# A change to a kernel

A Trainium2 kernel in raw Bass. Each change is traced through the code before it is run; then its result is given, and at the end why.

## The inputs

The reference program's inputs, by name, type and shape:

~~~text
x: float32 [128, 32, 256]
ctx_1024: float32 [128, 257, 256]
L0_xattn_Wq: float32 [256, 256]
L0_xattn_bq: float32 [256]
L0_xattn_Wk: float32 [256, 256]
L0_xattn_bk: float32 [256]
L0_xattn_Wv: float32 [256, 256]
L0_xattn_bv: float32 [256]
L0_attn_Wq: float32 [128, 256]
L0_attn_bq: float32 [128]
L0_attn_Wk: float32 [128, 256]
L0_attn_bk: float32 [128]
L0_attn_Wv: float32 [128, 256]
L0_attn_bv: float32 [128]
L0_attn_Wo: float32 [256, 128]
L0_attn_bo: float32 [256]
L0_ffn_w1: float32 [1024, 256]
L0_ffn_w2: float32 [256, 1024]
L1_xattn_wq: float32 [16, 16, 16]
L1_xattn_bq: float32 [16, 16]
L1_xattn_wk: float32 [16, 16, 16]
L1_xattn_bk: float32 [16, 16]
L1_xattn_wv: float32 [16, 16, 16]
L1_xattn_bv: float32 [16, 16]
L1_xattn_wo: float32 [256, 256]
L1_xattn_bo: float32 [256]
L1_attn_Wq: float32 [256, 256]
L1_attn_bq: float32 [256]
L1_attn_Wk: float32 [256, 256]
L1_attn_bk: float32 [256]
L1_attn_Wv: float32 [256, 256]
L1_attn_bv: float32 [256]
L1_ffn_router_w: float32 [8, 256]
L1_ffn_w1: float32 [8, 256, 1024]
L1_ffn_w2: float32 [8, 1024, 256]
~~~

## The kernel

This version passes the check below. Parts that the changes do not touch are left out, as marked.

~~~python
from contextlib import ExitStack
import numpy as np
import concourse.bass as bass
from concourse import mybir
F32 = mybir.dt.float32
BF16 = mybir.dt.bfloat16
U32 = mybir.dt.uint32
I32 = mybir.dt.int32
ALU = mybir.AluOpType
ACT = mybir.ActivationFunctionType
AX = mybir.AxisListType.X
P = 128
# ... lines 13 to 44 left out
    def at(self, r, k):
        return r * self.per + k
def most_blocks(tokens):
    return (tokens * TOPK + EXP * (P - 1)) // P
def build(nc, t_in, out):
    tiles = t_in["x"].shape[0]
# ... lines 51 to 58 left out
    with top:
# ... lines 60 to 67 left out
        const, at = {}, 0
# ... lines 69 to 73 left out
        zero = keep("zero", [P, D])
# ... lines 75 to 85 left out
        with main:
            loop = main.enter_context(ExitStack())
            closing = stack_phase(nc, first, t_in, const, logits, ps, constants, consts_loaded, zero, contexts, w2, w2_in, table, table_in, tab_i, places, places_in, rt,
# ... lines 89 to 103 left out
    def at(self, tile, name):
        return tile * len(self.names) + self.names.index(name) + 1
# ... lines 106 to 116 left out
def W(eng, s, t, k):
    eng.wait_ge(s.handle, s.at(t, k))
class Routing:
    def __init__(self, sb, sem, tiles):
        self.tiles = tiles
# ... lines 122 to 152 left out
def count_on_tensor(nc, pe, r, const, g, b, total):
    mm = nc.tensor.matmul
# ... lines 155 to 157 left out
    if total:
        mm(b[:, P:P + TOPK * EXP], const["ones"][:], r.run[:, n, :], start=True, stop=True).then_inc(r.total_ps, 1)
    mm(b[:, 0:n * TOPK * EXP], const["before"][:], r.hot_f[:, 0:n, :].rearrange("p t e -> p (t e)"), start=True, stop=False)
    mm(b[:, 0:n * TOPK * EXP], const["ones"][:], r.run[:, 0:n, :].rearrange("p t e -> p (t e)"), start=False, stop=True).then_inc(r.where_ps, 1)
# ... lines 162 to 385 left out
def stack_phase(nc, first, t_in, const, logits, ps, constants, consts_loaded, zero, contexts, w2, w2_in, table, table_in, tab_i, places, places_in, rt,
# ... lines 387 to 416 left out
    def small(part, name, width=1):
        return sb(f"{part}_{name}", [P, width])
# ... lines 419 to 444 left out
    x1, x2 = [[sb(f"{n}_{q}", [P, D]) for q in (0, 1)] for n in ("x1", "x2")]
    xb3_both, x5_both, xn5_both = [sb(n, [P, 2, D]) for n in ("x3_bias", "x5", "x5_norm")]
    xb3, x5, xn5 = [[both[:, q, :] for q in (0, 1)] for both in (xb3_both, x5_both, xn5_both)]
# ... lines 448 to 500 left out
    dve_s = {n: Steps(sem("vector_" + n), v) for n, v in {
# ... lines 502 to 506 left out
        "self1": ["q", "masked", "max", "turned", "probsT", "inv", "x5"],
# ... lines 508 to 518 left out
    v1_ps, o1_ok = unit_sig("x1_values_in_psum"), unit_sig("x1_last_key_added")
# ... lines 520 to 535 left out
    def bank(n):
        return ps[:, n, :]
    B = {"ff_hidden_T": 6, "ro_logits": 4, "s0_scores": 5, "c0_scores": 7, "V0": 5, "ff_down": 6, "rw": 7, "c0_probs_T": 5, "s0_values":
         4, "s0_out": 4, "q1_norm_T": 7, "c0_values": 5, "V1": 6, "q1_q": 7, "s1_norm_T": 4, "c0_att_T": 5, "ro_norm_T": 6, "c0_out": 5, "ff_in_T": 7,
         "s1_q": 4, "ff_up0": 6, "ff_up1": 7, "V2": 6, "V3": 5, "s1_v_scores": 7, "c0_norm_T": 6, "s0_norm_T": 5, "c0_q": 6,
         "s0_qkv": 5, "s1_values": 7, "s1_out": 4}
    def W(eng, s, r, k):
        eng.wait_ge(s.handle, s.at(r, k))
# ... lines 544 to 559 left out
    def at(t, step, *unit):
        name = step.__name__
        left = CLOSING.get(name, int(name in ("unit_own", "unit_inverse", "unit_scaled", "unit_turned") and unit[0] >= 2))
        if 0 <= t < tiles - left:
            step(t, *unit)
    SLOTS = range(-AHEAD, tiles + BEHIND)
    def tensor_steps(pe):
        mm = nc.tensor.matmul
        tr = nc.tensor.transpose
        def product(out, pairs):
            for n, (a, b) in enumerate(pairs):
                t = mm(out, a, b, start=n == 0, stop=n == len(pairs) - 1)
# ... lines 572 to 576 left out
        def route_counts(t):
            g = group_at(t, 2)
            if g is not None:
                W_bank(pe, (t + 4, (act_s["cross0"], "probs")), (t - 1, (dve_s["self1"], "x5")), (t - 2, (dve_s["self1"], "x5")))
                count_on_tensor(nc, pe, rt, const, g, bank(B["rw"]), g == IN_FIRST - 1)
            if t == TABLE_AT:
                W_bank(pe, (t + 4, (act_s["cross0"], "probs")), (t - 1, (dve_s["self1"], "x5")), (t - 2, (dve_s["self1"], "x5")))
# ... lines 584 to 604 left out
        def s1_v_scores(t):
            W(pe, dve_s["self1"], t, "q")
            W_counts(t)
            W_bank(pe, (t + 3, (act_s["ffn"], "gelu1")), (t + 2, (act_s["query1"], "q")), (t - 1, (dve_s["self1"], "x5")))
            product(bank(B["s1_v_scores"])[:, 0:D], [(xnT["self1"][:, k, :], full["a1_Wv"][:, k, :]) for k in range(H)])
            for k in range(H):
                for b in range(NB):
                    i = mm(bank(B["s1_v_scores"])[b * S:(b + 1) * S, D:D + S], q1T[:, k, b * S:(b + 1) * S], xnT["self1"][:, k, b * S:(b + 1) * S], start=k == 0, stop=k == H - 1)
            i.then_inc(pe_s["self1"].handle, 1)
        def s1_values(t):
            W(pe, dve_s["self1"], t, "probsT")
            mm(bank(B["s1_values"])[:, 0:D], probT["self1"][:, 0, :], val["self1"][:], start=True, stop=True).then_inc(pe_s["self1"].handle, 1)
        def ro_norm_T(t):
            W(pe, norm_s["router"], t, "norm")
            W_bank(pe, (t + 3, (o1_ok, 2)), (t + 2, (o1_ok, 3)), (t - 1, (act_s["router"], "normT")))
# ... lines 620 to 627 left out
    def vector_steps(dve):
# ... lines 629 to 644 left out
        def unit_own(t, u):
# ... lines 646 to 650 left out
            v_.tensor_tensor(own[q][:], bank(B[f"V{u}"])[:, 0:OWN1], lastv[q][:], ALU.add).then_inc(o1_ok.handle, 1)
        def unit_inverse(t, u):
            before = unit_before(t, u, 2)
            W(dve, o1_ok, t, u + 1)
# ... lines 655 to 683 left out
        def s1_x5(t):
# ... lines 685 to 689 left out
            v_.scalar_tensor_tensor(x5[q][:], bank(B["s1_values"])[:, 0:D], rinv["self1"][:], xb["self1"][:], ALU.mult, ALU.add).then_inc(dve_s["self1"].handle, 1)
        def ro_moments(t):
            W(dve, dve_s["self1"], t, "x5")
            moments("router", t, x5[t % 2][:])
        def ro_norm(t):
            dve.wait_ge(n_saved[t % 2], (t - t % 2) * 8 + 16)
            normalise("router", t, x5[t % 2][:], xn5[t % 2][:])
# ... lines 697 to 715 left out
    def gpsimd_steps(pool):
# ... lines 717 to 726 left out
        def s1_bias(t):
            W(pool, dve_s["self1_in"], t, "x")
            W_if(pool, t - 1, dve_s["self1"], "x5")
# ... lines 730 to 732 left out
        def unit_scaled(t, u):
# ... lines 734 to 737 left out
            W(pool, o1_ok, t, u + 1)
# ... lines 739 to 741 left out
    def sync_steps(sp):
        def save_x(t):
            W(sp, dve_s["self1"], t, "x5")
            sp.dma_start(out[t], x5[t % 2][:]).then_inc(x_saved[t % 2], 16)
# ... lines 746 to 748 left out
        def load_w2(t):
            W(sp, o1_ok, t, NB)
# ... lines 751 to 757 left out
    with nc.Block() as block:
        @block.sync
        def _(sp):
# ... lines 761 to 780 left out
            def next_batch(t, b):
                if t + RING < tiles:
                    W(sp, o1_ok, t, b + 1)
# ... lines 784 to 823 left out
            sp.dma_start(out[tiles], zero[:]).then_inc(zeroed, 16)
            sp.dma_start(xnorm[tiles], zero[:]).then_inc(zeroed, 16)
# ... lines 826 to 834 left out
        def _(pe):
            mm = nc.tensor.matmul
            tr = nc.tensor.transpose
            pe.wait_ge(zero_ok, 1)
            def keep_busy(n):
                for _ in range(n):
                    mm(ps[:, 3, 0:D], zero[:, 0:P], zero[:], start=True, stop=True)
            keep_busy(10)
            pe.wait_ge(fold_in, 48)
            for h in range(H):
                for k in range(H):
                    mm(ps[:, h, 0:D], setup_w["x0_Wq_T"][:, k, h * P:(h + 1) * P], setup_w["x0_Wk_T"][:, k, :], start=k == 0, stop=k == H - 1)
            for h in range(H):
                for k in range(H):
                    t = mm(ps[:, 5, h:h + 1], setup_w["x0_Wk_T"][:, k, h * P:(h + 1) * P], cols["x0_bq"][:, k:k + 1], start=k == 0, stop=k == H - 1)
# ... lines 850 to 853 left out
            def setup_scales():
                pe.wait_ge(su_q, 3)
                mm(ps[:, 2, 2 * D - 2:2 * D], const["ones"][:], fw_abs[:], start=True, stop=True).then_inc(su_mm, 1)
            def setup_folds():
                pe.wait_ge(setup_in, 16 * NS)
                for h in range(H):
                    for k in range(H):
                        mm(ps[:, h, D:2 * D], setup_w["a1_Wq_T"][:, k, h * P:(h + 1) * P], setup_w["a1_Wk_T"][:, k, :], start=k == 0, stop=k == H - 1)
                for h in range(H):
                    mm(ps[:, 2, h * P:(h + 1) * P], bd["x1_wq"][:, h, :], bd["x1_wk"][:, h, :], start=True, stop=True)
                for j in (0, 1):
                    for h in range(H):
                        mm(ps[h * HS:(h + 1) * HS, 3, j * D:(j + 1) * D], bd["x1_wv"][:, h, j * OWN:(j + 1) * OWN], setup_w["x1_woT"][:, h, :], start=True, stop=True)
                for h in range(H):
                    mm(ps[:, 0, h:1 + h], bd["x1_wk"][:, h, :], cols["x1_bq"][:, h:h + 1], start=True, stop=True)
                for h in range(H):
                    for k in range(H):
                        mm(ps[:, 0, 8 + h:9 + h], setup_w["a1_Wk_T"][:, k, h * P:(h + 1) * P], cols["a1_bq"][:, k:k + 1], start=k == 0, stop=k == H - 1)
                pe.wait_ge(su_cp, 1)
                for k in range(H):
                    t = mm(ps[:, 1, 0:D], bv_rep[:, k, :], setup_w["x1_woT"][:, k, :], start=k == 0, stop=k == H - 1)
                t.then_inc(su_mm, 1)
            product, product_in_halves, route_counts, W_counts, s1_out, s1_norm_T, s1_q, s1_v_scores, s1_values, ro_norm_T, ro_logits = tensor_steps(pe)
            def c0_norm_T(t):
                W(pe, norm_s["cross0"], t, "norm")
                W_bank(pe, (t - 4, (o1_ok, 3)), (t - 2, (act_s["ffn"], "gelu0")), (t - 1, (act_s["cross0"], "q")))
# ... lines 880 to 882 left out
            def c0_q(t):
# ... lines 884 to 886 left out
                for h in range(H):
                    i = product(bank(B["c0_q"])[:, h * P:(h + 1) * P], [(x0_A[:, k, h * P:(h + 1) * P], xnT["cross0"][:, k, :]) for k in range(H)])
                i.then_inc(pe_s["cross0"].handle, 1)
            def c0_scores(t):
# ... lines 891 to 895 left out
                W_bank(pe, (t - 5, (dve_s["self1"], "x5")), (t - 2, (act_s["ffn"], "gelu1")), (t - 1, (act_s["cross0"], "probs")))
                pe.wait_ge(c_in[m], (t - m) // RING * C_IN + C_FIRST)
                for k in range(H):
                    for b in range(NB):
                        i = mm(bank(B["c0_scores"])[b * S:(b + 1) * S, 0:KEYS], qT["cross0"][:, k, b * S:(b + 1) * S], cT[m][:, b, k, :], start=k == 0, stop=k == H - 1)
# ... lines 901 to 903 left out
            def c0_probs_T(t):
# ... lines 905 to 907 left out
                W_bank(pe, (t - 3, (o1_ok, 1)), (t - 1, (dve_s["self0"], "masked")))
# ... lines 909 to 911 left out
            def c0_values(t):
# ... lines 913 to 915 left out
                for k in range(KT):
                    for b in range(NB):
                        i = mm(bank(B["c0_values"])[b * S:(b + 1) * S, 0:D], probT["cross0"][:, k, b * S:(b + 1) * S], cn_heads[t % RING][:, b, k, :, 0:DH], start=k == 0, stop=k == KT - 1)
# ... lines 919 to 933 left out
            def s0_norm_T(t):
                W(pe, norm_s["self0"], t, "norm")
                W_bank(pe, (t - 3, (o1_ok, 4)))
# ... lines 937 to 939 left out
            def s0_qkv(t):
# ... lines 941 to 943 left out
                b = bank(B["s0_qkv"])
# ... lines 945 to 947 left out
            def s0_scores(t):
                W(pe, act_s["self0"], t, "qkv")
                for b in range(NB):
                    i = mm(bank(B["s0_scores"])[b * S:(b + 1) * S, 0:S], qT["self0"][:, 0, b * S:(b + 1) * S], kT[:, 0, b * S:(b + 1) * S], start=True, stop=True)
                i.then_inc(pe_s["self0"].handle, 1)
            def s0_values(t):
                W(pe, dve_s["self0"], t, "probsT")
                W_bank(pe, (t - 6, (dve_s["router"], "logits")), (t - 3, (dve_s["self1_in"], "x")), (t - 1, (dve_s["self0"], "x")))
                mm(bank(B["s0_values"])[:, 0:P], val["self0"][:, 0:HD], probT["self0"][:, 0, :], start=True, stop=True).then_inc(pe_s["self0"].handle, 1)
            def s0_out(t):
                W(pe, act_s["self0"], t, "attT")
                mm(bank(B["s0_out"])[:, 0:D], attT["self0"][:, 0, :], a0_woT[:], start=True, stop=True).then_inc(pe_s["self0"].handle, 1)
            def ff_in_T(t):
                W(pe, dve_s["ffn_in"], t, "quant")
                W_counts(t - 3)
                W_bank(pe, (t - 1, (act_s["query1"], "q")), (t + 1, (act_s["cross0"], "probs")))
                dst = bank(B["ff_in_T"]).bitcast(BF16)
                for h in range(H):
                    i = tr(dst[:, h * P:(h + 1) * P], xq[:, h * P:(h + 1) * P], identb[:])
                i.then_inc(pe_s["ffn_in"].handle, 1)
            def ff_up0(t):
                if t == 0:
                    pe.wait_ge(su_q, SU_Q)
                W(pe, act_s["ffn_in"], t, "inT")
                W_bank(pe, (t - 5, (act_s["router"], "normT")), (t - 2, (o1_ok, 2)), (t - 1, (dve_s["ffn"], "x")), (t + 1, (act_s["cross0"], "q")))
                product(bank(B["ff_up0"]), [(xqT[:, k, :], fw[0][:, k, 0:FF // 2]) for k in range(H)]).then_inc(pe_s["ffn"].handle, 1)
            def ff_up1(t):
                product(bank(B["ff_up1"]), [(xqT[:, k, :], fw[0][:, k, FF // 2:FF]) for k in range(H)]).then_inc(pe_s["ffn"].handle, 1)
            def ff_hidden_T(t):
                W(pe, dve_s["ffn"], t, "quant")
                W_bank(pe, (t + 2, (act_s["cross0"], "q")), (t - 2, (o1_ok, 3)))
                dst = bank(B["ff_hidden_T"]).bitcast(BF16)
                for k in range(FK):
                    i = tr(dst[:, k * P:(k + 1) * P], hq[:, k * P:(k + 1) * P], identb[:])
                i.then_inc(pe_s["ffn"].handle, 1)
            def ff_down(t):
                W(pe, act_s["ffn"], t, "hiddenT")
                product(bank(B["ff_down"])[:, 0:D], [(hqT[:, k, :], fw[1][:, k, :]) for k in range(FK)]).then_inc(pe_s["ffn"].handle, 1)
            def q1_norm_T(t):
                W(pe, norm_s["query1"], t, "norm")
                W_counts(t - 2)
                W_bank(pe, (t + 2, (act_s["cross0"], "probs")), (t - 3, (dve_s["self1"], "x5")))
                for h in range(H):
                    i = tr(bank(B["q1_norm_T"])[:, h * P:(h + 1) * P], xn["query1"][:, h * P:(h + 1) * P], ident[:])
                i.then_inc(pe_s["query1"].handle, 1)
            def q1_q(t):
                if t == 0:
                    pe.wait_ge(su_cp, SU_CP)
                W(pe, act_s["query1"], t, "normT")
                for h in range(H):
                    i = mm(bank(B["q1_q"])[:, h * P:(h + 1) * P], x1_B[:, h, :], xnT["query1"][:, h, :], start=True, stop=True)
                i.then_inc(pe_s["query1"].handle, 1)
            def unit_scores(t, u):
                if u == 0:
                    W(pe, blocks_s, t, "blocks")
                last = unit_before(t, u, 1)
                W_if(pe, last[0], t1_ok, 2 * last[1] + 2)
                for r in range(RG):
                    for h in range(H):
                        i = mm(ps[h * HS:(h + 1) * HS, r, 0:KEYS], qblk[t % 2][r * GD:(r + 1) * GD, h, u, :, :].rearrange("p e q -> p (e q)"),
                               cT[t % RING][r * GD:(r + 1) * GD, u, h, :], start=True, stop=True)
                i.then_inc(s1_ps.handle, 1)
            def unit_probs_T(t, u, j):
                W(pe, e1_ok, t, RG * u + 2 * j + 2)
                for r in (2 * j, 2 * j + 1):
                    for n in range(KT):
                        i = tr(ps[:, r, n * P:(n + 1) * P], p1[u % 2][:, r, n * P:(n + 1) * P], ident[:])
                i.then_inc(t1_ps.handle, 1)
            def values_of(t, u, b):
                W(pe, t1_ok, t, 2 * u + 2)
                for r in range(RG):
                    for n in range(KT):
                        for head in range(H * HG):
                            column = head // HG * (P // DH) + r * HG + head % HG
                            rows_of = slice(head * S, (head + 1) * S)
                            i = mm(b[rows_of, r * DH1:(r + 1) * DH1], p1T[u % 2][:, r, n, rows_of], cn_heads[t % RING][:, u, n, column, :], start=n == 0, stop=n == KT - 1)
                i.then_inc(v1_ps.handle, 1)
            def unit_values(t, u):
                if u == 0:
                    W_bank(pe, (t + 2, (dve_s["self0"], "masked")), (t - 1, (o1_ok, 4)))
                if u == 1:
                    W_bank(pe, (t + 1, (dve_s["ffn"], "x")), (t - 1, (o1_ok, 3)))
                if u == 2:
                    W_bank(pe, (t + 2, (act_s["ffn"], "gelu0")), (t - 3, (act_s["router"], "normT")))
# ... lines 1032 to 1037 stand in the diff
                at(s - 4, ro_logits)
# ... lines 1039 to 1055 stand in the diff
                at(s + 3, c0_att_T)
                at(s - 3, ro_norm_T)
                at(s, unit_probs_T, 3, 0)
                at(s, unit_probs_T, 3, 1)
                at(s + 3, c0_out)
                at(s + 2, ff_in_T)
                at(s - 1, s1_q)
                at(s + 2, ff_up0)
# ... lines 1064 to 1078 stand in the diff
            for s in SLOTS:
                slot(s)
        @block.scalar
        def _(act):
            A = nc.scalar.activation
            nc.scalar.dma_start(fw_raw[0].rearrange("p (h f) -> p h f", h=H), t_in["f1"].rearrange("(h p) f -> p h f", p=P)).then_inc(fw_in, 16)
            nc.scalar.dma_start(fw_raw[1].rearrange("p (k d) -> p k d", k=FK), t_in["f2"].rearrange("(k p) d -> p k d", p=P)).then_inc(fw_in, 16)
            for n in COLS:
                nc.scalar.dma_start(cols[n][:], t_in[n]).then_inc(setup_in, 16)
            for n in SETUP[2:]:
                nc.scalar.dma_start(setup_w[n], t_in[n].rearrange("(h p) d -> p h d", p=P)).then_inc(setup_in, 16)
            for n, buf in bd.items():
                nc.scalar.dma_start(buf, t_in[n]).then_inc(setup_in, 16)
            act.wait_ge(su_first, FIRST)
            def c0_norm_T(t):
                W(act, pe_s["cross0"], t, "normT")
                A(xnT["cross0"][:], halves(bank(B["c0_norm_T"])), ACT.Copy).then_inc(act_s["cross0"].handle, 1)
            def c0_q(t):
                W(act, pe_s["cross0"], t, "q")
                for h in range(H):
                    i = A(qT["cross0"][:, h, :], halves(bank(B["c0_q"]))[:, h, :], ACT.Identity, bias=x0_c[:, h:h + 1])
                i.then_inc(act_s["cross0"].handle, 1)
            def c0_probs(t):
                W(act, dve_s["cross0"], t, "max")
                A(prob["cross0"][:], bank(B["c0_scores"])[:, 0:KEYS], ACT.Exp, bias=nmax["cross0"][:], accum_out=rsum["cross0"][:]).then_inc(act_s["cross0"].handle, 1)
            def c0_probs_T(t):
                W(act, pe_s["cross0"], t, "probsT")
                A(probT["cross0"][:], halves(bank(B["c0_probs_T"])), ACT.Copy).then_inc(act_s["cross0"].handle, 1)
            def c0_att_T(t):
                W(act, pe_s["cross0"], t, "attT")
                A(attT["cross0"][:], halves(bank(B["c0_att_T"])), ACT.Copy).then_inc(act_s["cross0"].handle, 1)
            def s0_norm_T(t):
                W(act, pe_s["self0"], t, "normT")
                A(xnT["self0"][:], halves(bank(B["s0_norm_T"])), ACT.Copy).then_inc(act_s["self0"].handle, 1)
            def s0_qkv(t):
                if t == 0:
                    act.wait_ge(wload, 16 * NW)
                W(act, pe_s["self0"], t, "qkv")
                b = bank(B["s0_qkv"])
                A(qT["self0"][:, 0, :], b[:, 0:P], ACT.Identity, bias=a0_col["a0_bq"][:])
                A(kT[:, 0, :], b[:, P:2 * P], ACT.Identity, bias=a0_col["a0_bk"][:])
                A(val["self0"][:, 0:HD], b[:, 2 * P:3 * P], ACT.Copy).then_inc(act_s["self0"].handle, 1)
            def s0_probs(t):
                W(act, dve_s["self0"], t, "max")
                A(prob["self0"][:], masked["self0"][:], ACT.Exp, bias=nmax["self0"][:], accum_out=rsum["self0"][:]).then_inc(act_s["self0"].handle, 1)
            def s0_values(t):
                W(act, pe_s["self0"], t, "values")
                A(attT["self0"][:, 0, :], bank(B["s0_values"])[:, 0:P], ACT.Identity, bias=a0_col["a0_bv"][:]).then_inc(act_s["self0"].handle, 1)
            def ff_in_T(t):
                W(act, pe_s["ffn_in"], t, "inT")
                A(xqT[:].rearrange("p h t -> p (h t)"), bank(B["ff_in_T"]).bitcast(BF16)[:, 0:H * P], ACT.Copy).then_inc(act_s["ffn_in"].handle, 1)
            def ff_gelu0(t):
                W(act, pe_s["ffn"], t, "up0")
                W(act, dve_s["ffn_in"], t, "dequant")
                A(hid[:, 0:FF // 2], bank(B["ff_up0"]), ACT.Gelu, scale=dq[:, 0:1]).then_inc(act_s["ffn"].handle, 1)
            def ff_gelu1(t):
                W(act, pe_s["ffn"], t, "up1")
                A(hid[:, FF // 2:FF], bank(B["ff_up1"]), ACT.Gelu, scale=dq[:, 0:1]).then_inc(act_s["ffn"].handle, 1)
            def exp_table(t):
                A(exp_ready[:], const["row"][:], ACT.Exp, scale=0.0)
            def ff_hidden_T(t):
                W(act, pe_s["ffn"], t, "hiddenT")
                A(hqT[:].rearrange("p k t -> p (k t)"), bank(B["ff_hidden_T"]).bitcast(BF16), ACT.Copy).then_inc(act_s["ffn"].handle, 1)
            def q1_norm_T(t):
                W(act, pe_s["query1"], t, "normT")
                A(xnT["query1"][:], halves(bank(B["q1_norm_T"])), ACT.Copy).then_inc(act_s["query1"].handle, 1)
            def q1_q(t):
                if t == 0:
                    act.wait_ge(su_cp, SU_CP)
                W(act, pe_s["query1"], t, "q")
                for h in range(H):
                    i = A(qT["query1"][:, h, :], halves(bank(B["q1_q"]))[:, h, :], ACT.Identity, bias=x1_c[:, h:h + 1])
                i.then_inc(act_s["query1"].handle, 1)
            def unit_probs(t, u, r):
                if r == 0:
                    last = unit_before(t, u, 2)
                    W_if(act, last[0], lv_ok, last[1] + 1)
# ... lines 1156 to 1168 left out
            def slot(s):
# ... lines 1170 to 1204 left out
                at(s + 3, c0_q)
# ... lines 1206 to 1209 left out
                at(s + 2, s0_qkv)
# ... lines 1211 to 1217 left out
        def _(pool):
            tt = nc.gpsimd.tensor_tensor
            nc.gpsimd.memset(zero[:], 0.0).then_inc(zero_ok, 1)
# ... lines 1221 to 1225 left out
            inverse_std, plus_bias, s1_rstd, s1_bias, ro_rstd, unit_scaled = gpsimd_steps(pool)
            def c0_rstd(t):
                inverse_std("cross0", t)
            def c0_bias(t):
                m = t % RING
                pool.wait_ge(x_in[m], (t - m) * (32 // RING) + 32)
                W_if(pool, t - 1, dve_s["cross0"], "x")
                plus_bias("cross0", xb["cross0"], xin[m], "x0_bv")
            def s0_rstd(t):
                inverse_std("self0", t)
            def s0_bias(t):
                if t == 0:
                    pool.wait_ge(wload, 16 * NW)
                W(pool, dve_s["cross0"], t, "x")
                W_if(pool, t - 1, dve_s["self0"], "x")
                plus_bias("self0", xb["self0"], x1[t % 2], "a0_bo")
            def ff_rstd(t):
                inverse_std("ffn_in", t)
            def q1_rstd(t):
                inverse_std("query1", t)
            def q1_bias(t):
                if t == 0:
                    pool.wait_ge(su_cp, SU_CP)
                W(pool, dve_s["ffn"], t, "x")
                plus_bias("query1", xb3[t % 2], x3, "x1_bo")
            def q1_blocks(t):
                W(pool, act_s["query1"], t, "q")
                for h in range(H):
                    i = tt(qblk[t % 2][:, h], qT["query1"][:, h, :].rearrange("p (b q) -> p b q", b=NB).unsqueeze(2).broadcast_to([P, NB, HG, S]),
                           const["head_of_dim"][:].unsqueeze(1).unsqueeze(3).broadcast_to([P, NB, HG, S]), ALU.mult)
                i.then_inc(blocks_s.handle, 1)
            def unit_last(t, u):
                last = unit_before(t, u, 2)
                W_if(pool, last[0], o1_ok, last[1] + 1)
                W(pool, e1_ok, t, RG * u + RG)
                tt(lastv[u % 2][:].rearrange("p (r d) -> p r d", r=RG), lastk[t % RING][:, u, :].rearrange("p (r d) -> p r d", r=RG),
                   p1[u % 2][:, :, KEYS - 1:KEYS].broadcast_to([P, RG, DH1]), ALU.mult).then_inc(lv_ok.handle, 1)
            pool.sem_inc(waits_carried, 1)
            def write_entry(t, k):
                g = [n for n, (first, _) in enumerate(GROUPS) if first <= t][-1]
                if (t, k) == (0, 0):
                    pool.wait_ge(entries_in, 16)
                    pool.wait_ge(table_ok, 16)
                if t == GROUPS[g][0] and k == 0:
                    W(pool, routed, g, "place")
                    pool.wait_ge(waits_carried, g + 1)
                    tt(rt.waiting[:], const["row"][:], const["row"][:], ALU.add).then_inc(waits_carried, 1)
                    pool.wait_ge(waits_carried, g + 2)
                nc.gpsimd.indirect_dma_start(table, bass.IndirectOffsetOnAxis(ap=place[:, t, k:k + 1], axis=0), entries[:, t, k, :], None).then_inc(table_in, 16)
            def scatter_behind(s, t_values, u_values):
                for t in tiles_scattered(s, u_values == 0):
                    W_if(pool, t_values, v1_ps, u_values + 1)
                    for k in range(TOPK):
                        write_entry(t, k)
            def first_gather(u):
                W(pool, first.from_ok, u, 1)
                pool.wait_ge(waits_carried, IN_FIRST + 1 + u)
                tt(rt.waiting[:], const["row"][:], const["row"][:], ALU.add).then_inc(waits_carried, 1)
                pool.wait_ge(waits_carried, IN_FIRST + 2 + u)
                nc.gpsimd.indirect_dma_start(first.xe[u][:], None, xnorm[0:IN_FIRST * GROUP].rearrange("t p d -> (t p) d"),
                                             bass.IndirectOffsetOnAxis(ap=first.from_ix[u][:], axis=0)).then_inc(first.xe_in[u], 16)
            def slot(s):
                at(s + 1, unit_scaled, 1)
                at(s + 2, q1_blocks)
                at(s + 1, unit_last, 3)
                at(s + 4, s0_rstd)
                at(s + 4, s0_bias)
                at(s + 1, unit_scaled, 2)
                at(s + 1, unit_scaled, 3)
                scatter_behind(s, s + 1, 3)
                at(s + 2, unit_last, 0)
                at(s + 2, q1_bias)
                at(s, s1_bias)
                at(s - 1, ro_rstd)
                if s == tiles - 3:
                    first_gather(0)
                at(s + 5, c0_bias)
# ... lines 1303 to 1315 stand in the diff
        def _(dve):
            v_ = nc.vector
            dve.wait_ge(su_mm, 1)
            v_.tensor_copy(x0_A[:], ps[:, 0:2, 0:D]).then_inc(su_first, 1)
            v_.tensor_copy(x0_c[:], ps[:, 5, 0:H]).then_inc(su_first, 1)
            dve.wait_ge(first_in, 32)
            v_.tensor_scalar(rows["x0_bv"][:], rows["x0_bv"][:], float(D) ** -0.5, None, ALU.mult).then_inc(su_first, 1)
            v_.tensor_scalar(full["x0_Wv"][:], full["x0_Wv"][:], float(D) ** -0.5, None, ALU.mult).then_inc(su_first, 1)
            def setup_sizes():
                dve.wait_ge(consts_loaded, 16)
                v_.tensor_copy(identb[:], ident[:]).then_inc(su_q, 1)
                dve.wait_ge(fw_in, 32)
                for n in (0, 1):
                    v_.tensor_reduce(fw_abs[:, n:n + 1], fw_raw[n], AX, ALU.add, apply_absolute_value=True).then_inc(su_q, 1)
            def setup_scales():
                dve.wait_ge(su_mm, 2)
                v_.tensor_scalar(fw_scale[:], ps[:, 2, 2 * D - 2:2 * D], 1.0 / (D * FF), EPS, ALU.mult, ALU.max).then_inc(su_q, 1)
                dve.wait_ge(su_q, 4)
                v_.reciprocal(fw_inv[:], fw_scale[:]).then_inc(su_q, 1)
                dve.wait_ge(su_q, 5)
                for n in (0, 1):
                    v_.tensor_scalar(fw_raw[n], fw_raw[n], fw_inv[:, n:n + 1], MAGIC, ALU.mult, ALU.add).then_inc(su_q, 1)
            def setup_rounded():
                dve.wait_ge(su_q, 7)
                for n in (0, 1):
                    v_.tensor_scalar(fw_raw[n], fw_raw[n], MAGIC, 1.0, ALU.subtract, ALU.min).then_inc(su_q, 1)
            def setup_bias_rows():
                dve.wait_ge(setup_in, 16 * NS)
                for h in range(H):
                    t = v_.tensor_copy(bv_rep[:, h, :], cols["x1_bv"][:, h:h + 1].to_broadcast([P, P]))
                t.then_inc(su_cp, 1)
            def setup_clipped():
                dve.wait_ge(su_q, 9)
                v_.tensor_scalar(fw[0][:].rearrange("p h f -> p (h f)"), fw_raw[0], -1.0, None, ALU.max).then_inc(su_q, 1)
                v_.tensor_scalar(fw[1][:].rearrange("p k d -> p (k d)"), fw_raw[1], -1.0, None, ALU.max).then_inc(su_q, 1)
            def setup_folds():
                dve.wait_ge(su_mm, 3)
                v_.tensor_copy(a1_A[:], ps[:, 0:2, D:2 * D]).then_inc(su_cp, 1)
                v_.tensor_copy(x1_B[:], halves(ps[:, 2, :])).then_inc(su_cp, 1)
                v_.tensor_copy(x1_W[:], ps[:, 3, :].rearrange("p (j d) -> p j d", j=2)).then_inc(su_cp, 1)
                v_.tensor_copy(x1_c[:], ps[:, 0, 0:H]).then_inc(su_cp, 1)
                v_.tensor_copy(a1_c[:], ps[:, 0, 8:8 + H]).then_inc(su_cp, 1)
                dve.wait_ge(wload, 16 * NW)
                v_.tensor_tensor(rows["x1_bo"][:], ps[:, 1, 0:D], rows["x1_bo"][:], ALU.add).then_inc(su_cp, 1)
            for q in (0, 1):
                dve.sem_inc(x_saved[q], 16)
                dve.sem_inc(n_saved[q], 16)
            moments, normalise, masked_max, inverse_sum, unit_own, unit_inverse, unit_turned, s1_x, s1_moments, s1_norm, s1_qT, s1_masked, in_blocks, s1_turned, s1_inv, s1_x5, ro_moments, ro_norm, ro_logits = vector_steps(dve)
            def c0_moments(t):
                m = t % RING
                dve.wait_ge(x_in[m], (t - m) * (32 // RING) + 32)
                moments("cross0", t, xin[m][:])
            def c0_norm(t):
                normalise("cross0", t, xin[t % RING][:], xn["cross0"][:])
                if t == 0:
                    setup_sizes()
            def c0_max(t):
                W(dve, pe_s["cross0"], t, "scores")
                v_.tensor_reduce(nmax["cross0"][:], bank(B["c0_scores"])[:, 0:KEYS], AX, ALU.max, negate=True).then_inc(dve_s["cross0"].handle, 1)
            def c0_inv(t):
                inverse_sum("cross0", t)
                if t == 0:
                    setup_scales()
            def c0_att(t):
                W(dve, pe_s["cross0"], t, "values")
                v_.scalar_tensor_tensor(att[:], lastq[t % RING][:], prob["cross0"][:, KEYS - 1:KEYS], bank(B["c0_values"])[:, 0:D], ALU.mult, ALU.add).then_inc(dve_s["cross0"].handle, 1)
                if t == 0:
                    setup_rounded()
            def c0_x(t):
                W(dve, pe_s["cross0"], t, "out")
                W(dve, bias_s["cross0"], t, "x_bias")
                W(dve, dve_s["cross0"], t, "inv")
                v_.scalar_tensor_tensor(x1[t % 2][:], bank(B["c0_out"])[:, 0:D], rinv["cross0"][:], xb["cross0"][:], ALU.mult, ALU.add).then_inc(dve_s["cross0"].handle, 1)
                if t == 0:
                    setup_bias_rows()
            def s0_moments(t):
                W(dve, dve_s["cross0"], t, "x")
# ... lines 1393 to 1432 left out
                if t == 0:
                    dve.wait_ge(su_q, SU_Q)
                W(dve, norm_s["ffn_in"], t, "norm")
                row_scale("ffn_in", t, 0, xn["ffn_in"])
                quantise("ffn_in", t, 0, xn["ffn_in"], xr, xq)
            def ff_hidden_scale(t):
                W(dve, act_s["ffn"], t, "gelu1")
                row_scale("ffn", t, 1, hid)
            def ff_quantise_hidden(t):
                quantise("ffn", t, 1, hid, hid, hq)
            def ff_x(t):
                W(dve, pe_s["ffn"], t, "down")
                W(dve, dve_s["ffn"], t, "dequant")
                W_if(dve, t - 1, bias_s["query1"], "x_bias")
                v_.scalar_tensor_tensor(x3[:], bank(B["ff_down"])[:, 0:D], dq[:, 1:2], x2[t % 2][:], ALU.mult, ALU.add).then_inc(dve_s["ffn"].handle, 1)
            def q1_moments(t):
                W(dve, dve_s["ffn"], t, "x")
                moments("query1", t, x3[:])
            def q1_norm(t):
                normalise("query1", t, x3[:], xn["query1"][:])
            def unit_max(t, u, j):
                if j == 0:
                    W(dve, s1_ps, t, u + 1)
                v_.tensor_reduce(nmax1[u % 2][:, 2 * j:2 * j + 2], ps[:, 2 * j:2 * j + 2, 0:KEYS], AX, ALU.max, negate=True).then_inc(m1_ok.handle, 1)
            RoutingOnVector(nc, dve, rt, const, cap, None).clear()
            rv = RoutingOnVector(nc, dve, rt, const, cap, lambda g: bank(B["rw"]), dve_s["router"])
            first_table = rv.block_table(0, 0, IN_FIRST * GROUP)
            def routing(s, j):
                first_turn = [rv.best, rv.shifted, rv.first_key, rv.first_top, rv.first_hot, rv.rest, rv.second, rv.second_key]
                second_turn = [rv.second_rank, rv.second_top, rv.second_hot, rv.run_0, rv.run_1, rv.run_2, rv.run_3, None]
                third_turn = [rv.sum, rv.share, rv.where, rv.second_share, rv.held, rv.kept, rv.both, rv.gate]
                fourth_turn = [rv.both_columns, rv.address, rv.address_sum, rv.whole, rv.column, rv.column_f, rv.place, None]
                for turn, steps in enumerate((first_turn, second_turn, third_turn, fourth_turn)):
                    g = group_at(s, turn)
                    if g is not None and steps[j]:
                        if steps[j] == rv.where and g == IN_FIRST - 1:
                            next(first_table)
                        steps[j](g, *GROUPS[g])
                        if steps[j] == rv.where:
                            rv.carry(g, *GROUPS[g])
                if (s, j) > (TOTAL_AT, 2) and (s, j) < (TABLE_AT, 2):
                    next(first_table, None)
                if (s, j) == (TABLE_AT, 2):
                    rv.rows(0, bank(B["rw"]), tab_i[0])
            def first_from(u):
                if u == 0:
                    dve.wait_ge(places_in[0], 16)
                column = dve.value_load(tab_i[0][0:1, bass.ds(u + P, 1)], min_val=0, max_val=EXP * tiles)
                v_.tensor_copy(first.from_ix[u][:], places[0][:, column, 0:1]).then_inc(first.from_ok.handle, 1)
            def slot(s):
                at(s, unit_own, 0)
                at(s + 1, ff_x)
                at(s, unit_inverse, 0)
                at(s + 1, q1_moments)
                routing(s - 1, 2)
                at(s + 3, c0_inv)
                at(s - 1, s1_norm)
                at(s, unit_turned, 0)
                at(s + 1, q1_norm)
                at(s + 2, s0_x)
                at(s, unit_max, 3, 0)
                at(s + 2, ff_moments)
                at(s, unit_max, 3, 1)
                at(s + 3, c0_att)
                at(s, unit_own, 1)
                at(s + 2, ff_norm)
                at(s, unit_inverse, 1)
                routing(s - 1, 3)
                at(s + 2, ff_quantise_in)
                at(s + 4, c0_norm)
                at(s + 3, c0_x)
                routing(s - 1, 4)
                at(s + 3, s0_moments)
                at(s + 5, c0_moments)
                at(s, unit_turned, 1)
                at(s - 1, s1_qT)
                at(s + 3, s0_norm)
# ... lines 1510 to 1519 stand in the diff
                    first_from(0)
                    first_from(1)
                at(s + 2, ff_quantise_hidden)
                at(s + 1, unit_max, 1, 0)
                at(s, unit_turned, 3)
                at(s - 1, s1_turned)
                routing(s - 1, 5)
                at(s + 1, unit_max, 1, 1)
                at(s - 1, s1_inv)
                routing(s - 1, 6)
                at(s - 2, ro_norm)
                at(s - 1, s1_x5)
                routing(s - 1, 7)
                routing(s, 0)
                at(s, s1_x)
                at(s, s1_moments)
                at(s - 1, ro_moments)
                at(s - 3, ro_logits)
                routing(s, 1)
                at(s + 3, s0_masked)
                at(s + 1, unit_max, 2, 0)
                at(s + 1, unit_max, 2, 1)
                at(s + 4, c0_max)
                at(s + 3, s0_scaled)
            for s in SLOTS:
                slot(s)
    return sync_steps, tensor_steps, scalar_steps, gpsimd_steps, vector_steps
def expert_phase(nc, first, closing, t_in, const, ps, xnorm, table, table_in, places, places_in, tab_i, rt, w2, w2_in, out, tiles, blocks, cap, sem, sig, sb):
    ident = const["ident"]
    w1 = [first.w1, sb("w1_block1", [P, H, FF])]
    exp_table = sb("exp_table", [P, 1])
    hold = sb("rt_hold", [P, 1])
    gate_of = [sb(f"gate_of{b}", [P, 1]) for b in (0, 1)]
    from_ix, xe, w1_in, xe_in, from_ok = first.from_ix, first.xe, first.w1_in, first.xe_in, first.from_ok
    to_ix = [sb(f"to_ix{b}", [P, 1], U32) for b in (0, 1)]
    xeT = [sb(f"xeT{b}", [P, H, P]) for b in (0, 1)]
    heT = [sb(f"heT{b}", [P, FK, P]) for b in (0, 1)]
    ye = [sb(f"ye{b}", [P, D]) for b in (0, 1)]
    gate_ok = sig("block_gates_staged", 1)
    carried = sem("waits_carried")
    ye_out = [sem(f"block_out{b}") for b in (0, 1)]
    xeT_ps, xeT_ok, up_ps, heT_ok = sig("block_xT_in_psum", 1), sig("block_xT_ready", 1), sig("block_upT_in_psum", 2), sig("block_hiddenT", 2)
    y_ps, ye_ok = sig("block_y_in_psum", 1), sig("block_y", 1)
    LAST = len(rt.GROUPS) - 1
    LATE = tiles - IN_FIRST * GROUP
    first_n = whole_blocks(IN_FIRST * GROUP)
    STARTED = 3
    EARLY = LATE + STARTED + 1
    one = (EARLY, EARLY + (first_n - 3 - EARLY) // 2 * 2)
    two_from = (first_n + 2) // 2 * 2
    two = (two_from, two_from + (blocks - 3 - two_from) // 2 * 2)
    late_counts = ps[:, 4, :]
    sync_steps, tensor_steps, scalar_steps, gpsimd_steps, vector_steps = closing
    def round_of(u, n):
        return n if n is not None else int(u >= first_n)
    def skewed(eng, block_work, u0=STARTED):
        for u in range(u0, EARLY):
            block_work(u, u % 2)
        with eng.Fori(one[0] // 2, one[1] // 2) as i:
            for b in (0, 1):
                block_work(i * 2 + b, b, 0)
        for u in range(one[1], two[0]):
            block_work(u, u % 2)
        with eng.Fori(two[0] // 2, two[1] // 2) as i:
            for b in (0, 1):
                block_work(i * 2 + b, b, 1)
        for u in range(two[1], blocks):
            block_work(u, u % 2)
    def is_at(u, *at):
        return isinstance(u, int) and u in at
    def reaches(u, ahead):
        return not isinstance(u, int) or u + ahead < blocks
    with nc.Block() as block:
        @block.vector
        def _(dve):
            v_ = nc.vector
            rv = RoutingOnVector(nc, dve, rt, const, cap, lambda g: late_counts)
# ... lines 1597 to 1615 left out
            def late_choice(g):
                for step in (rv.best, rv.shifted, rv.first_key, rv.first_top, rv.first_hot, rv.rest, rv.second, rv.second_key,
                             rv.second_rank, rv.second_top, rv.second_hot, rv.run_0, rv.run_1, rv.run_2, rv.run_3):
                    step(g, *rt.GROUPS[g])
            def late_places(g):
                if g == LAST:
                    next(second_table)
                for step in (rv.sum, rv.share, rv.where, rv.second_share, rv.held, rv.kept, rv.both, rv.gate,
                             rv.both_columns, rv.address, rv.address_sum, rv.whole, rv.column, rv.column_f, rv.place):
                    step(g, *rt.GROUPS[g])
                    if step == rv.where and g < LAST:
# ... lines 1627 to 1630 left out
            def block_copies(u, b, n=None):
# ... lines 1632 to 1646 left out
                if is_at(u, 10, 11):
                    for _ in range(10):
# ... lines 1649 to 1697 left out
        def _(pe):
            mm = nc.tensor.matmul
# ... lines 1700 to 1705 left out
            def down_part(u, b, e, lo, hi):
# ... lines 1707 to 1710 left out
                for k in range(lo, hi):
                    t = mm(ps[:, 3, 0:D], heT[b][:, k, :], w2[:, e, k, :], start=k == 0, stop=k == FK - 1)
                if hi == FK:
                    t.then_inc(y_ps.handle, 1)
            def up_part(u, b, lo, hi):
# ... lines 1716 to 1720 left out
                for f in range(lo, hi):
                    half, at = f // (FK // 2), f % (FK // 2) * P
                    for k in range(H):
                        t = mm(ps[:, half, at:at + P], w1[b][:, k, f * P:(f + 1) * P], xeT[b][:, k, :], start=k == 0, stop=k == H - 1)
# ... lines 1725 to 1782 left out
        def _(act):
# ... lines 1784 to 1811 left out
        def _(pool):
# ... lines 1813 to 1893 left out
        def _(sp):
# ... lines 1895 to 1948 left out
    B = a["x"].shape[0]
    tiles = B // NB
# ... lines 1951 to 2000 left out
~~~

## The check

Each version is built for the chip and then run in the instruction-level simulator with its race detector on. The run must end, and the outputs must be finite and agree with the reference within bounds. A version can fail by a data race, a semaphore race, a deadlock, NaN or inf, wrong values, a read of memory that it has not written, or a refusal by the build. The simulator fills memory that was never written with NaN and refuses most reads of bytes that still belong to an earlier tile.

## Change 1, to the kernel above

~~~diff
--- before.py
+++ after.py
@@ -1032,6 +1032,11 @@
                 if u == 3:
                     W_bank(pe, (t + 3, (dve_s["cross0"], "x")), (t, (o1_ok, 1)))
                 values_of(t, u, bank(B[f"V{u}"]))
+            def fill(s, step, n, b, ok, t, k):
+                if step >= tiles > s:
+                    W(pe, ok, t, k)
+                    for _ in range(n):
+                        mm(bank(b)[:, 0:P], zero[:, 0:P], zero[:, 0:P], start=True, stop=True)
             def slot(s):
                 at(s, unit_probs_T, 1, 1)
                 at(s + 1, ff_hidden_T)
@@ -1039,17 +1044,21 @@
                 at(s + 2, s0_scores)
                 at(s, unit_scores, 2)
                 at(s + 3, c0_scores)
+                fill(s, s + 3, 4, B["c0_scores"], dve_s["self1"], s - 2, "x5")
                 at(s, unit_values, 0)
                 at(s + 1, ff_down)
+                fill(s, s + 1, 4, B["ff_down"], o1_ok, s - 1, 3)
                 at(s, unit_probs_T, 2, 0)
                 route_counts(s - 1)
                 at(s + 3, c0_probs_T)
                 at(s + 2, s0_values)
                 at(s, unit_probs_T, 2, 1)
                 at(s + 2, s0_out)
+                fill(s, s + 2, 3, B["c0_values"], o1_ok, s, 1)
                 at(s, unit_scores, 3)
                 at(s + 1, q1_norm_T)
                 at(s + 3, c0_values)
+                fill(s, s + 3, 4, B["c0_values"], o1_ok, s, 1)
                 at(s, unit_values, 1)
                 at(s + 1, q1_q)
                 at(s - 1, s1_norm_T)
@@ -1064,15 +1073,17 @@
                 at(s + 2, ff_up1)
                 at(s + 1, unit_scores, 0)
                 at(s, unit_values, 2)
+                at(s, unit_values, 3)
                 at(s - 1, s1_v_scores)
                 at(s + 4, c0_norm_T)
-                at(s, unit_values, 3)
                 at(s + 1, unit_probs_T, 0, 0)
                 at(s + 3, s0_norm_T)
                 at(s + 1, unit_probs_T, 0, 1)
                 at(s + 4, c0_q)
+                fill(s, s + 4, 4, B["c0_q"], o1_ok, s, 3)
                 at(s + 1, unit_scores, 1)
                 at(s + 3, s0_qkv)
+                fill(s, s + 3, 6, B["s0_qkv"], o1_ok, s, 4)
                 at(s, s1_out)
                 at(s - 1, s1_values)
                 at(s + 1, unit_probs_T, 1, 0)
@@ -1303,13 +1314,13 @@
                 at(s + 2, unit_last, 1)
                 at(s + 1, s1_rstd)
                 at(s + 2, unit_scaled, 0)
-                scatter_behind(s, s + 2, 0)
                 if s == tiles - 3:
                     first_gather(1)
                 at(s + 3, q1_rstd)
                 at(s + 6, c0_rstd)
                 at(s + 4, ff_rstd)
                 at(s + 2, unit_last, 2)
+                scatter_behind(s, s + 2, 0)
             for s in SLOTS:
                 slot(s)
         @block.vector
@@ -1510,10 +1521,10 @@
                 at(s + 1, unit_max, 0, 0)
                 at(s + 1, unit_max, 0, 1)
                 at(s, unit_own, 2)
-                at(s + 2, ff_hidden_scale)
                 at(s, unit_own, 3)
                 at(s, unit_inverse, 2)
                 at(s, unit_inverse, 3)
+                at(s + 2, ff_hidden_scale)
                 at(s, unit_turned, 2)
                 at(s - 1, s1_masked)
                 if s == tiles - 2:
~~~

### Trace

1. Hunks in order.
   - PE gains `fill`: a wait, then n matmuls of `zero` into columns 0:P of one bank.
   - Six `fill` calls are added: bank 7 on `dve_s["self1"]` "x5" of s-2; bank 6 on `o1_ok` (s-1,3); bank 5 on (s,1) twice; bank 6 on (s,3); bank 5 on (s,4).
   - `unit_values` 3 (V3, bank 5) moves ahead of `s1_v_scores` (bank 7) and `c0_norm_T` (bank 6).
   - On Pool, `scatter_behind(s, s + 2, 0)` moves to the slot's end.
   - On DVE, `ff_hidden_scale` moves behind `unit_own` 3 and both inverses.

2. Operands of `fill`. `zero` is [P, D]. `pe.wait_ge(zero_ok, 1)` precedes `keep_busy`, which already multiplies it. The output is 128 fp32 columns, inside one bank. `start=True` clears the written bits of the whole bank (the Trainium skill, PSUM page), so a group left open in that bank would suffer. Every product here closes within its own step, and PE matmuls run in program order. The operands close.

3. First fill, bank 7, s = tiles-3 to tiles-1. The last writer on the queue is `s1_values(s-2)` in slot s-1, and `s1_x5` reads it and increments "x5". Is an older reader uncovered? `s1_v_scores(s-2)` waited on gelu1 of s+1 or, at s = tiles-1, on q of s, and `ff_in_T(s+1)`, where it runs, on q of s. The wait on x5(s-2) covers the rest. At s = tiles-1 it names tile tiles-3, whose x5 belongs to vector slot tiles-2. The table for `CLOSING` is left out, so how many of its last tiles are deferred is not shown.

4. Second fill, bank 6, only s = tiles-1. The last writer is V2(s-1), and its reader `unit_own(s-1, 2)` gives `o1_ok` 3 of tile tiles-2. No `c0_norm_T` or `c0_q` follows there. Third and fourth fills, bank 5: V0(s) was just written, `unit_own(s, 0)` reads it, and (s,1) is the matching count. For unit 0 the default of `left` is 0, so that step does run at tiles-1. These close.

5. Fifth fill: `fill(s, s + 4, 4, B["c0_q"], o1_ok, s, 3)`. The guard `step >= tiles > s` holds for s = tiles-4 to tiles-1. At s = tiles-4 it waits for `unit_own(tiles-4, 2)`, the reader of V2(s), so the bank is free.
   At s = tiles-1 the wait is on tile tiles-1, count 3. With four units per tile (`load_w2` uses NB, and (o1_ok, 4) is the last) and 16 tiles as an example, the target is 15*4 + 3 = 63. Who raises it there?

6. The only printed increment of `o1_ok` is in `unit_own`. The vector slot issues it through `at(s, unit_own, 2)`. That `at` says `left = CLOSING.get(name, int(name in ("unit_own", ...) and unit[0] >= 2))` and runs only if `0 <= t < tiles - left`. For t = tiles-1, u = 2, left is 1, and tiles-1 < tiles-1 is false. The step is skipped, so in the example the count stops at 60 + 2 = 62. PE waits for 63.

7. Could `CLOSING` hold `unit_own` with 0? Then its default would be pointless; the explicit `unit[0] >= 2` clause shows the deferral of units 2 and 3. The deferred steps are handed out by `return sync_steps, ... vector_steps` to `expert_phase`, in a second `nc.Block()`. PE must leave the first block before it can serve the second. Whether vector could reach the deferred `unit_own` without PE turns on the block boundary and on lines left out. Late routing and block copies there depend on PE products. A normal `c0_norm_T(t)` waits on (t-4, 3) with t < tiles, so it reached only tile tiles-5; the fill extends that wait to the tile whose own step is deferred.

8. Sixth fill: (s,4) at s = tiles-1 has the same gap, `unit_own(tiles-1, 3)`. For tiles-3 and tiles-2 it is sound: V3(s) is read by `unit_own` 3, issued in the same vector slot.

9. V3 moved. Its wait is cross0 "x" of t+3 or, with t+3 past the last tile, (t,1), both from vector steps before `unit_own` 2; `values_of` waits on `t1_ok` 8. The activation slot's order is left out in part. `unit_probs_T(s,3,1)` still precedes it. `s1_v_scores` uses bank 7 and keeps its own waits, so no bank is shared.

10. `ff_hidden_scale(s+2)` now follows `unit_own` 3, which needs V3. PE reaches V3 without needing that tile's hidden scale, so no cycle forms. The interior of `row_scale` is left out.

11. Pool scatter: it waits `v1_ps` (s+2,1), while `unit_last(s+2, 2)` ahead of it already waits for `o1_ok` (s+2,1). `first_gather(1)` now runs first in slot tiles-3, but `first_gather(0)` earlier already demanded IN_FIRST + 1 carried waits, so the first IN_FIRST groups had begun. This closes.

12. Weighing: no bank conflict or stale operand appears. The fifth fill in the last slot waits for an increment deferred to the next block; the sixth repeats it. PE is expected to stop there on every schedule, with the remaining doubt in the block boundary. The forecast is a deadlock.

Verdict before the run: it deadlocks (chance of passing: 12 in 100).

### Result

The version deadlocked.

~~~text
DeadlockException: Deadlock detected!
simulate(): machine quiescent with 40 timeline(s) still parked — deadlock:
  core 0 I-11921: parked on SemWait { wait: SyncWait { sync_type: semaphore, id: 196, ant_name: Some("x1_last_key_added"), wait_mode: sem_ge_imm, wait_value: Some(127), wait_reg: None }, receive_overhead_ns: 29 }
  core 0 I-22906: parked on SemWait { wait: SyncWait { sync_type: semaphore, id: 97, ant_name: Some("barrier_Pool_Activation_PE_DVE_SP_release"), wait_mode: sem_ge_imm, wait_value: Some(1), wait_reg: None }, receive_overhead_ns: 4 }
  core 0 I-22910: parked on SemWait { wait: SyncWait { sync_type: semaphore, id: 97, ant_name: Some("barrier_Pool_Activation_PE_DVE_SP_release"), wait_mode: sem_ge_imm, wait_value: Some(1), wait_reg: None }, receive_overhead_ns: 11 }
[cut]
~~~

## Trying a fix

Steps 5 to 7 found it: "x1_last_key_added" is `o1_ok`, and 127 is 31*4 + 3, the fifth fill's target in the last slot of 32 tiles. Step 8's sixth fill would ask 128 there. Both must stay out of that slot, sparing undrained V2 and V3.

~~~diff
--- before.py
+++ after.py
@@ -1081,8 +1081,10 @@
                 at(s + 1, unit_probs_T, 0, 1)
                 at(s + 4, c0_q)
-                fill(s, s + 4, 4, B["c0_q"], o1_ok, s, 3)
+                if s < tiles - 1:
+                    fill(s, s + 4, 4, B["c0_q"], o1_ok, s, 3)
                 at(s + 1, unit_scores, 1)
                 at(s + 3, s0_qkv)
-                fill(s, s + 3, 6, B["s0_qkv"], o1_ok, s, 4)
+                if s < tiles - 1:
+                    fill(s, s + 3, 6, B["s0_qkv"], o1_ok, s, 4)
                 at(s, s1_out)
                 at(s - 1, s1_values)
~~~

In every remaining slot the two fills wait for `unit_own` steps that the same vector slot issues. The parked PE wait stands after the first four fills of the last slot, so those were already passed. No new count or buffer is added, and the matmuls dropped carry no result. The remaining risk is a fault that the stop hid, in the second block or in the moved steps whose helpers are left out; a pass is likely. Chance of passing: 82 in 100.

The patched version passed the check.

The run confirms that without the fifth and sixth fills of the last slot the check passes, so the waits and moved lines that remain end in the simulator; the patched version was not run on a chip. The patch cures the fault and gives up ten filler matmuls there. That V2 and V3 of the last tile stand undrained at those points is a guess, since `CLOSING` is left out. No hunk was tested alone.

## Why change 1 failed

The rule comes from the code: a wait in the first block's slot loop may name only increments that are raised before that block ends. The guard in the vector side's `at` decides which `unit_own` steps those are.

Before the change the transposes into these two banks late in the slot kept to it: `c0_norm_T(t)` names tile t - 4 and `s0_norm_T(t)` tile t - 3, and `at` skips both once t reaches `tiles`. `fill` is called without `at`, and its own guard `tiles > s` lets the last tile through.

A chip would hang as well: the semaphore wait is unsatisfiable, a cause the Trainium skill's hang page lists. That is not run.

The trace in hindsight. The forecast was right. Steps 5 and 6 decided it: the fifth fill in the last slot against the deferred `unit_own`. Step 6's example of 62 against 63 becomes 126 against 127 at 32 tiles.

Step 4 is false in "The last writer is V2(s-1)": the fifth fill of slot tiles-2 writes bank 6 after V2(s-1). Both are PE writes and the reader is still covered.

Steps 6 and 7 rested on the omitted `CLOSING`; the wait still parked when the machine went quiescent shows that the increment never came. The parked barrier fits the block-boundary reading without naming the engines held there. Step 8's wait is absent from the patched version and was never reached in the failing one. Step 3 left the last tiles' x5 open and step 4 took unit 0 as running; the patched version keeps those waits and passes. Steps 9 and 10 leaned on unseen lines.

To carry over. When a wait is added to a software-pipelined loop whose last steps are deferred to a later block, compute its target in each of the last slots and find the increment that reaches it before the block's barrier, using the guard of the producing engine's own step.
